# Two residual graph layers with layer normalisation over a dense 4096-node adjacency

A Trainium2 kernel in raw Bass, and a series of changes to it. Each change is traced through the code, then its result is given.

Input features and the running sum are kept transposed in eight blocks of 512 nodes. A first pass forms the layer 0 features block by block: the Tensor engine multiplies float32r high and low parts into `hw_ps`, the Vector and Scalar engines each scale half of the products by `node`, and GpSimd folds the Scalar engine's half. Then, for each of eight rows, eight adjacency tiles are split into `adj_hi` and `adj_lo`, accumulated in `acc_ps`, and followed by bias, relu, residual and normalisation. One row later the normalised features become messages, which are multiplied by distance weights made with Ln and Exp in the ring `wts` and added into `sumT`; a tail normalises `sumT` and stores it. Each engine runs its own program, counted semaphores order them, and later buffers reuse the SBUF and PSUM space of the first pass.

## The reference

~~~python
import numpy as np
import jax
import jax.numpy as jnp
def _softmax(x, axis=-1):
    return jax.nn.softmax(x, axis=axis)
def _gelu(x):
    return jax.nn.gelu(x, approximate=True)
def _silu(x):
    return jax.nn.silu(x)
def _sigmoid(x):
    return jax.nn.sigmoid(x)
def _layernorm(x, axis=-1, eps=1e-05):
    m = jnp.mean(x, axis=axis, keepdims=True)
    v = jnp.var(x, axis=axis, keepdims=True)
    return (x - m) / jnp.sqrt(v + eps)
def _scatter_add(tgt, idx, src, axis=0):
    return tgt.at[idx].add(src)
def _segment_sum(src, seg, n):
    return jax.ops.segment_sum(src, seg, n)
kernel_name = 'mk_adj_resnorm_d2_adj_r2_c0c3eb'
def setup_inputs(seed: int=0):
    np.random.seed(seed)
    _w = jnp.asarray
    def _rec_inputs():
        import jax
        import jax.numpy as jnp
        _gk = jax.random.key(seed)
        x = -8.776e-05 + 1 * jax.random.normal(jax.random.fold_in(_gk, 1), (4096, 128), jnp.float32)
        _a = jax.random.bernoulli(jax.random.fold_in(_gk, 2), 0.000976562, (4096, 4096))
        _a = jnp.logical_or(_a, jnp.eye(4096, dtype=bool))
        _af = _a.astype(jnp.float32)
        _af = _af * jax.random.uniform(jax.random.fold_in(_gk, 3), (4096, 4096), jnp.float32, 0.05, 1)
        adj = _af
        return (x, adj)
    x, adj = _rec_inputs()
    def _L0_gnn_setup():
        import jax, jax.numpy as jnp
        import numpy as np
        N = 10000
        D = 128
        F = 128
        K = F // 8
        key = jax.random.key(seed)
        k1, k2, k3, k4, k5 = jax.random.split(key, 5)
        h = jax.random.normal(k1, (N, D), dtype=jnp.float32)
        adj = jax.random.uniform(k2, (N, N), dtype=jnp.float32)
        W1 = jax.random.normal(k3, (D, K), dtype=jnp.float32) * 0.05
        W2 = jax.random.normal(k4, (K, D, F), dtype=jnp.float32) * 0.05
        b = jax.random.normal(k5, (K, F), dtype=jnp.float32) * 0.05
        return {'h': h, 'adj': adj, 'W1': W1, 'W2': W2, 'b': b}
    _L0_gnn_all = _L0_gnn_setup()
    _L0_gnn_in = {k: v for k, v in _L0_gnn_all.items() if k in ('W1', 'W2', 'b')}
    del _L0_gnn_all
    def _L1_gnn_setup():
        import jax, jax.numpy as jnp
        import numpy as np
        N = 4096
        D = 128
        CUTOFF = 1.0
        MU = 1.0
        SIGMA = 0.5
        def sensitivity(r, mu, sigma):
            return jnp.exp(-(1.0 / r - 1.0 / mu) ** 2 / (2.0 * sigma * sigma))
        key = jax.random.key(seed)
        k_z, k_d, k_w = jax.random.split(key, 3)
        z = jax.random.normal(k_z, (N, D), dtype=jnp.float32)
        dist_matrix = jax.random.uniform(k_d, (N, N), dtype=jnp.float32) * 2.0 + 0.05
        W = jax.random.normal(k_w, (D, D), dtype=jnp.float32)
        B = jnp.zeros((D,), dtype=jnp.float32)
        return {'z': z, 'dist_matrix': dist_matrix, 'W': W, 'B': B}
    _L1_gnn_all = _L1_gnn_setup()
    _L1_gnn_in = {k: v for k, v in _L1_gnn_all.items() if k in ('W', 'B')}
    del _L1_gnn_all
    return {'x': x, 'adj': adj, 'L0_gnn_W1': _L0_gnn_in['W1'], 'L0_gnn_W2': _L0_gnn_in['W2'], 'L0_gnn_b': _L0_gnn_in['b'], 'L1_gnn_W': _L1_gnn_in['W'], 'L1_gnn_B': _L1_gnn_in['B']}
def reference(x, adj, L0_gnn_W1, L0_gnn_W2, L0_gnn_b, L1_gnn_W, L1_gnn_B):
    import jax
    import jax.numpy as jnp
    def _L0_gnn_ref(h, adj, W1, W2, b):
        import jax, jax.numpy as jnp
        import numpy as np
        N = 10000
        D = 128
        F = 128
        K = F // 8
        node = h @ W1
        hw = jnp.einsum('nc,kcf->nkf', h, W2)
        x = jnp.einsum('nk,nkf->nf', node, hw)
        x = adj @ x
        x = x + node @ b
        return jax.nn.relu(x)
    def _L1_gnn_ref(z, dist_matrix, W, B):
        import jax, jax.numpy as jnp
        import numpy as np
        N = 4096
        D = 128
        CUTOFF = 1.0
        MU = 1.0
        SIGMA = 0.5
        def sensitivity(r, mu, sigma):
            return jnp.exp(-(1.0 / r - 1.0 / mu) ** 2 / (2.0 * sigma * sigma))
        msg = z @ W + B
        sens = sensitivity(dist_matrix, MU, SIGMA)
        weights = jnp.where(dist_matrix < CUTOFF, sens, 0.0)
        return weights @ msg
    x = _layernorm(x + _L0_gnn_ref(x, adj, L0_gnn_W1, L0_gnn_W2, L0_gnn_b), axis=-1)
    x = _layernorm(x + _L1_gnn_ref(x, adj, L1_gnn_W, L1_gnn_B), axis=-1)
    return x
_drawn_inputs = setup_inputs
def setup_inputs(seed=0):
    import zlib
    import numpy as np
    out = dict(_drawn_inputs(seed))
    spreads = {'L1_gnn_B': (0.0, 0.592)}
    factors = {}
    for name, (base, spread) in spreads.items():
        noise = np.random.default_rng([zlib.crc32(name.encode()), seed]).standard_normal(out[name].shape)
        drawn = base * np.exp(spread * noise) if base else spread * noise
        out[name] = jnp.asarray(drawn.astype(out[name].dtype))
    for name, factor in factors.items():
        out[name] = (out[name] * factor).astype(out[name].dtype)
    return out
~~~

## The kernel

This version passes the check below.

~~~python
from contextlib import ExitStack
import concourse.bass as bass
from concourse import mybir
F32 = mybir.dt.float32
F32R = mybir.dt.float32r
ALU = mybir.AluOpType
ACT = mybir.ActivationFunctionType
P = 128
CH = 4
BW = CH * P
EPS = 1e-5
TINY = 2.0 ** -60
SCALE_STEP = 0
ACT_ROUNDS = (0, 2, 4, 6)
VECTOR_SPLITS = (0, 1, 2, 3, 4, 5, 6, 7)
RING = 4
LAG = 3
LEAD = 1
SPLIT_LEAD = 3
ROW_LEAD = 5
COL_LEAD = 3
L1_BANKS = 4
EARLY = 5
TAIL_LAG = 2
MEAN_LAG = 1
SQUARE_LAG = 2
SCALE_LAG = 3
def at_least(engine, semaphore, count):
    if not isinstance(count, int) or count > 0:
        engine.wait_ge(semaphore, count)
def block_of(tensor, index):
    return tensor[:, bass.ds(index * BW, BW)]
def gnn_kernel(nc, adjT, xT, W1, W1T, W2, b0, W, B, outT):
    NB = adjT.shape[0]
    K = W1.shape[1]
    D = xT.shape[0]
    N = NB * BW
    KG = CH
    QUARTERS = K // KG
    HALF = CH // 2
    GROUPS = HALF * QUARTERS
    STEPS = HALF * (K + 1)
    FOLDS = HALF * (K.bit_length() - 1)
    assert D == P and xT.shape[1] == N and NB % RING == 0 and NB % 2 == 0
    with ExitStack() as ctx:
        def sb(name, shape, dt=F32, stack=ctx):
            return stack.enter_context(nc.sbuf_tensor(name, shape, dt))
        def psum(name, shape, stack=ctx):
            return stack.enter_context(nc.psum_tensor(name, shape, F32))
        def sem(name):
            return ctx.enter_context(nc.semaphore(name))
        x0_hi = sb("x0_hi", [P, NB * CH, P], F32R)
        x0_lo = sb("x0_lo", [P, NB * CH, P], F32R)
        sumT = sb("sumT", [P, N])
        row_in = sb("row_in", [P, RING, CH, BW])
        col_in = sb("col_in", [P, RING, CH, BW])
        wts = sb("wts", [P, RING, CH, BW])
        x_row = sb("x_row", [P, BW])
        W_sb = sb("W_sb", [P, P])
        W1_sb = sb("W1_sb", [P, K])
        W1T_sb = sb("W1T_sb", [K, P])
        b0_sb = sb("b0_sb", [K, P])
        W1b = sb("W1b", [P, P])
        B_sb = sb("B_sb", [P, CH, P])
        mean_w = sb("mean_w", [P, P])
        node = sb("node", [P, 2, CH, K])
        with ExitStack() as first:
            W2_hi = sb("W2_hi", [P, K, P], F32R, first)
            W2_lo = sb("W2_lo", [P, K, P], F32R, first)
            x_in = sb("x_in", [P, 2, BW], F32, first)
            x_hi = sb("x_hi", [P, 2, BW], F32R, first)
            x_lo = sb("x_lo", [P, 2, BW], F32R, first)
            x0_acc = sb("x0_acc", [P, 2, CH, P], F32, first)
            part_acc = sb("part_acc", [P, HALF, 2, P], F32, first)
            prods = sb("prods", [P, HALF, K, P], F32, first)
        adj_hi = sb("adj_hi", [P, 2, CH, BW], F32R)
        adj_lo = sb("adj_lo", [P, 2, CH, BW], F32R)
        y = sb("y", [P, BW])
        yc = sb("yc", [P, BW])
        sq = sb("sq", [P, BW])
        rstd = sb("rstd", [P, BW])
        x1T = sb("x1T", [P, BW])
        msg = sb("msg", [P, CH, P])
        W2_in = wts[:, 0, :, :].rearrange("p c (k f) -> p (c k) f", f=P)
        sq_f = [row_in[:, s, 0, :] for s in range(2)]
        rstd_f = [row_in[:, s, 1, :] for s in range(2)]
        acc_ps = psum("acc_ps", [P, BW])
        mean_ps = psum("mean_ps", [P, BW])
        node_ps = [acc_ps[:, 0:CH * K], mean_ps[:, 0:CH * K]]
        with ExitStack() as first:
            hw_ps = psum("hw_ps", [P, 2, 2, KG, P], first)
        l1_ps = psum("l1_ps", [P, L1_BANKS, BW])
        var_ps = psum("var_ps", [P, BW])
        msg_ps = psum("msg_ps", [P, CH, P])
        mean_f = [mean_ps[:, :], msg_ps[:, :, :].rearrange("p c f -> p (c f)")]
        var_f = [var_ps[:, :], acc_ps[:, :]]
        const_in = sem("const_in")
        w1_in = sem("w1_in")
        w2_in = sem("w2_in")
        x_in_sem = [sem(f"x_in_{s}") for s in range(2)]
        x_row_in = sem("x_row_in")
        row_tile_in = [sem(f"row_tile_in_{s}") for s in range(RING)]
        col_tile_in = [sem(f"col_tile_in_{s}") for s in range(RING)]
        mean_w_filled = sem("mean_w_filled")
        sum_cleared = sem("sum_cleared")
        w1b_made = sem("w1b_made")
        w1b_copied = sem("w1b_copied")
        w2_hi_made = sem("w2_hi_made")
        w2_lo_made = sem("w2_lo_made")
        x_hi_made = sem("x_hi_made")
        x_lo_made = sem("x_lo_made")
        node_made = sem("node_made")
        node_copied = sem("node_copied")
        hw_made = [sem(f"hw_made_{h}") for h in range(2)]
        prods_made = sem("prods_made")
        fold_step = sem("fold_step")
        sum_step = sem("sum_step")
        x0_hi_made = sem("x0_hi_made")
        x0_lo_made = sem("x0_lo_made")
        adj_hi_made = [sem(f"adj_hi_made_{s}") for s in range(2)]
        adj_lo_made = [sem(f"adj_lo_made_{s}") for s in range(2)]
        row_tile_done = sem("row_tile_done")
        acc_done = sem("acc_done")
        y_made = sem("y_made")
        mean_made = sem("mean_made")
        yc_made = sem("yc_made")
        sq_made = sem("sq_made")
        var_made = sem("var_made")
        ln_var_made = sem("ln_var_made")
        rstd_made = sem("rstd_made")
        x1_made = sem("x1_made")
        x1_added = sem("x1_added")
        msg_made = sem("msg_made")
        msg_copied = sem("msg_copied")
        ln_made = sem("ln_made")
        inv_made = sem("inv_made")
        square_made = sem("square_made")
        exp_made = sem("exp_made")
        wts_made = sem("wts_made")
        col_tile_done = sem("col_tile_done")
        sum_added = sem("sum_added")
        out_made = sem("out_made")
        out_stored = sem("out_stored")
        CONSTS = 4 * 16
        def row_tile_count(r, g):
            return 16 * (NB // RING * r + g // RING + 1)
        def numbered(c, u):
            return NB * c + u, u % RING, u % NB, c + u // NB
        def exists(r, g):
            return not isinstance(r, int) or 0 <= NB * r + g < NB * NB
        def is_early(c, u):
            return isinstance(c, int) and NB * c + u < RING
        def tail_tiles(g):
            if g == LAG - 2:
                return list(range(g - LAG, g - TAIL_LAG + 1))
            return [g - (LAG if g < LAG - 2 else TAIL_LAG)]
        def dve_steps(n):
            return KG * (n + 1) + (n + 1) // QUARTERS
        def lo_count(r, g):
            return NB // 2 * r + g // 2 + 1
        block = ctx.enter_context(nc.Block())
        @block.sync
        def _(sp):
            def load_row_tile(r, g):
                at_least(sp, adj_lo_made[g % 2], lo_count(r, g - RING))
                sp.dma_start(row_in[:, g % RING, :, :], adjT[r + g // NB, g % NB]).then_inc(row_tile_in[g % RING], 16)
            def load_col_tile(c, u):
                t, slot, j, col = numbered(c, u)
                at_least(sp, wts_made, t - RING + 1)
                sp.dma_start(col_in[:, slot, :, :], adjT[j, col]).then_inc(col_tile_in[slot], 16)
            def load_x_row(r):
                at_least(sp, y_made, r)
                sp.dma_start(x_row[:, :], block_of(xT, r)).then_inc(x_row_in, 16)
            def load_x(pair, s):
                g = pair * 2 + s
                at_least(sp, x_lo_made, g - 1)
                at_least(sp, node_made, g - 1)
                sp.dma_start(x_in[:, s, :], block_of(xT, g)).then_inc(x_in_sem[s], 16)
            sp.dma_start(W2_in, W2.rearrange("k c f -> c k f")).then_inc(w2_in, 16)
            load_x(0, 0)
            sp.dma_start(W1_sb[:, :], W1).then_inc(w1_in, 16)
            load_x(0, 1)
            sp.dma_start(W1T_sb[:, :], W1T).then_inc(const_in, 16)
            sp.dma_start(b0_sb[:, :], b0).then_inc(const_in, 16)
            sp.dma_start(W_sb[:, :], W).then_inc(const_in, 16)
            sp.dma_start(B_sb[:, :, :], B).then_inc(const_in, 16)
            load_x_row(0)
            for s in range(2):
                load_x(1, s)
            for g in range(RING):
                load_row_tile(0, g)
                load_col_tile(0, g)
            with sp.Fori(2, NB // 2) as pair:
                for s in range(2):
                    load_x(pair, s)
            for g in range(RING, ROW_LEAD):
                load_row_tile(0, g)
            def loads(r):
                if not isinstance(r, int) or 0 < r < NB:
                    load_x_row(r)
                for g in range(NB):
                    if exists(r, g + ROW_LEAD):
                        load_row_tile(r, g + ROW_LEAD)
                    if exists(r - 1, g + COL_LEAD) and not is_early(r - 1, g + COL_LEAD):
                        load_col_tile(r - 1, g + COL_LEAD)
            for r in (0, 1):
                loads(r)
            with sp.Fori(2, NB - 1) as r:
                loads(r)
            for r in (NB - 1, NB):
                loads(r)
            for j in range(NB):
                sp.wait_ge(out_made, j + 1)
                sp.dma_start(block_of(outT, j), block_of(sumT, j)).then_inc(out_stored, 16)
            sp.wait_ge(out_stored, 16 * NB)
        @block.tensor
        def _(pe):
            def node_product(pair, s):
                g = pair * 2 + s
                pe.wait_ge(x_in_sem[s], 16 * (pair + 1))
                at_least(pe, node_copied, g - 1)
                for c in range(CH):
                    mm = pe.matmul(node_ps[s][:, c * K:(c + 1) * K], x_in[:, s, c * P:(c + 1) * P], W1_sb[:, :],
                                   start=True, stop=True)
                mm.then_inc(node_made, 1)
            def hidden(pair, s):
                g = pair * 2 + s
                pe.wait_ge(x_lo_made, g + 1)
                for n in range(GROUPS):
                    for half in range(2):
                        c = HALF * half + n // QUARTERS
                        q = n % QUARTERS
                        if half == 0:
                            at_least(pe, sum_step, (g - int(n < 2)) * STEPS + dve_steps((n - 2) % GROUPS))
                        else:
                            at_least(pe, prods_made, g * GROUPS + n - 1)
                        out = hw_ps[:, half, n % 2, :, :]
                        nodes = slice(c * P, (c + 1) * P)
                        ks = slice(q * KG, (q + 1) * KG)
                        pe.matmul(out, x_hi[:, s, nodes], W2_hi[:, ks, :], start=True, stop=False)
                        pe.matmul(out, x_hi[:, s, nodes], W2_lo[:, ks, :], start=False, stop=False)
                        pe.matmul(out, x_lo[:, s, nodes], W2_hi[:, ks, :], start=False,
                                  stop=True).then_inc(hw_made[half], 1)
            def first_stage(pair, s):
                if not isinstance(pair, int) or pair * 2 + s + 1 < NB:
                    node_product(pair + s, 1 - s)
                hidden(pair, s)
            def row_tile(r, g):
                if g == 0:
                    at_least(pe, y_made, r)
                if isinstance(r, int) and r == 0:
                    pe.wait_ge(x0_lo_made, g + 1)
                pe.wait_ge(adj_lo_made[g % 2], lo_count(r, g))
                for c in range(CH):
                    k, s = g * CH + c, g % 2
                    pe.matmul(acc_ps[:, :], x0_hi[:, k, :], adj_hi[:, s, c, :], start=(g == 0 and c == 0), stop=False)
                    pe.matmul(acc_ps[:, :], x0_lo[:, k, :], adj_hi[:, s, c, :], start=False, stop=False)
                    mm = pe.matmul(acc_ps[:, :], x0_hi[:, k, :], adj_lo[:, s, c, :], start=False, stop=False)
                mm.then_inc(row_tile_done, 1)
            def node_bias(r):
                pe.wait_ge(x_row_in, 16 * (r + 1))
                if isinstance(r, int) and r == 0:
                    pe.wait_ge(w1b_copied, 1)
                pe.matmul(acc_ps[:, :], W1b[:, :], x_row[:, :], start=False, stop=True).then_inc(acc_done, 1)
            def mean(r):
                pe.wait_ge(y_made, r + 1)
                pe.matmul(mean_ps[:, :], mean_w[:, :], y[:, :], start=True, stop=True).then_inc(mean_made, 1)
            def variance(r):
                pe.wait_ge(sq_made, r + 1)
                pe.matmul(var_ps[:, :], mean_w[:, :], sq[:, :], start=True, stop=True).then_inc(var_made, 1)
            def messages(r):
                pe.wait_ge(x1_made, r + 1)
                for c in range(CH):
                    mm = pe.matmul(msg_ps[:, c, :], x1T[:, c * P:(c + 1) * P], W_sb[:, :], start=True, stop=True)
                mm.then_inc(msg_made, 1)
            def col_tile(c, u):
                t, slot, j, col = numbered(c, u)
                if j == 0:
                    pe.wait_ge(msg_copied, col + 1)
                at_least(pe, sum_added, t - L1_BANKS + 1)
                pe.wait_ge(wts_made, t + 1)
                for k in range(CH):
                    mm = pe.matmul(l1_ps[:, j % L1_BANKS, :], msg[:, k, :], wts[:, slot, k, :],
                                   start=(k == 0), stop=(k == CH - 1))
                mm.then_inc(col_tile_done, 1)
            def row(r):
                before = not isinstance(r, int) or r > 0
                for g in range(NB):
                    if before and g == LAG - 1:
                        messages(r - 1)
                    row_tile(r, g)
                    if g == NB - 1:
                        node_bias(r)
                    if exists(r - 1, g - LAG):
                        col_tile(r - 1, g - LAG)
                    if before and g == 0:
                        variance(r - 1)
                    if g == NB - 1:
                        mean(r)
            def tail(g):
                if g == LAG - 1:
                    messages(NB - 1)
                for u in tail_tiles(g):
                    if u < NB:
                        col_tile(NB - 1, u)
                if g == 0:
                    variance(NB - 1)
                i = g - TAIL_LAG - MEAN_LAG
                if 0 <= i < NB:
                    pe.wait_ge(sum_added, NB * (NB - 1) + i + 1)
                    pe.matmul(mean_f[i % 2], mean_w[:, :], block_of(sumT, i),
                              start=True, stop=True).then_inc(mean_made, 1)
                i = g - TAIL_LAG - SCALE_LAG
                if 0 <= i < NB:
                    pe.wait_ge(sq_made, NB + i + 1)
                    pe.matmul(var_f[i % 2], mean_w[:, :], sq_f[i % 2],
                              start=True, stop=True).then_inc(var_made, 1)
            pe.wait_ge(w1_in, 16)
            node_product(0, 0)
            pe.wait_ge(const_in, CONSTS)
            pe.matmul(var_ps[:, 0:P], W1T_sb[:, :], b0_sb[:, :], start=True, stop=True).then_inc(w1b_made, 1)
            pe.wait_ge(w2_lo_made, 1)
            for s in range(2):
                first_stage(0, s)
            with pe.Fori(1, NB // 2 - 1) as pair:
                for s in range(2):
                    first_stage(pair, s)
            for s in range(2):
                first_stage(NB // 2 - 1, s)
            pe.wait_ge(mean_w_filled, 1)
            for r in (0, 1):
                row(r)
            with pe.Fori(2, NB - 1) as r:
                row(r)
            row(NB - 1)
            for g in range(NB + TAIL_LAG + SCALE_LAG):
                tail(g)
        @block.scalar
        def _(act):
            def copy_node(g, s):
                act.wait_ge(node_made, g + 1)
                at_least(act, sum_step, (g - 1) * STEPS)
                at_least(act, prods_made, (g - 1) * GROUPS)
                act.activation(node[:, s, :, :], node_ps[s].rearrange("p (c k) -> p c k", k=K),
                               ACT.Copy).then_inc(node_copied, 1)
            def first_stage(pair, s):
                g = pair * 2 + s
                if not isinstance(pair, int) or g + 1 < NB:
                    copy_node(g + 1, 1 - s)
                act.wait_ge(node_copied, g + 1)
                for n in range(GROUPS):
                    c2, q = n // QUARTERS, n % QUARTERS
                    act.wait_ge(hw_made[1], g * GROUPS + n + 1)
                    if q == 0:
                        at_least(act, fold_step, (g - 1) * FOLDS + (c2 + 1) * FOLDS // HALF)
                    for kk in range(KG):
                        k = q * KG + kk
                        op = act.activation(prods[:, c2, k, :], hw_ps[:, 1, n % 2, kk, :], ACT.Copy,
                                            scale=node[:, s, HALF + c2, k:k + 1])
                    op.then_inc(prods_made, 1)
            def take_ln(c, u):
                t, slot, _, _ = numbered(c, u)
                act.wait_ge(col_tile_in[slot], 16 * (NB // RING * c + u // RING + 1))
                at_least(act, col_tile_done, t - RING + 1)
                act.activation(wts[:, slot, :, :], col_in[:, slot, :, :], ACT.Ln, bias=TINY).then_inc(ln_made, 1)
            def take_inverse(c, u):
                t, slot, _, _ = numbered(c, u)
                act.wait_ge(ln_made, t + 1)
                act.activation(wts[:, slot, :, :], wts[:, slot, :, :], ACT.Exp, scale=-1.0).then_inc(inv_made, 1)
            def take_exp(c, u):
                t, slot, _, _ = numbered(c, u)
                act.wait_ge(square_made, t + 1)
                act.activation(wts[:, slot, :, :], wts[:, slot, :, :], ACT.Exp, bias=-2.0,
                               scale=-2.0).then_inc(exp_made, 1)
            def round_adj(r, g):
                act.wait_ge(row_tile_in[g % RING], row_tile_count(r, g))
                at_least(act, row_tile_done, NB * r + g - 1)
                act.activation(adj_hi[:, g % 2, :, :], row_in[:, g % RING, :, :],
                               ACT.Copy).then_inc(adj_hi_made[g % 2], 1)
            def square(n, into, centred):
                act.wait_ge(yc_made, n + 1)
                act.activation(into, centred, ACT.Square).then_inc(sq_made, 1)
            def inverse_root(n, into, variance):
                act.wait_ge(var_made, n + 1)
                act.activation(into, variance, ACT.Ln, bias=EPS).then_inc(ln_var_made, 1)
                act.wait_ge(ln_var_made, n + 1)
                act.activation(into, into, ACT.Exp, scale=-0.5).then_inc(rstd_made, 1)
            act.preload_act_table_set("natural_log_exp_and_others")
            copy_node(0, 0)
            for s in range(2):
                first_stage(0, s)
            with act.Fori(1, NB // 2 - 1) as pair:
                for s in range(2):
                    first_stage(pair, s)
            for s in range(2):
                first_stage(NB // 2 - 1, s)
            for half in range(2):
                act.wait_ge(hw_made[half], NB * GROUPS)
            for g in range(SPLIT_LEAD):
                if g in ACT_ROUNDS:
                    round_adj(0, g)
            def row(r):
                before = not isinstance(r, int) or r > 0
                for g in range(NB):
                    c, u = (r - 1, g + LEAD) if before else (0, g + LEAD - EARLY)
                    starts = exists(c, u) and not (before and is_early(c, u))
                    if starts:
                        take_ln(c, u)
                    if before and g == 0:
                        inverse_root(r - 1, rstd[:, :], var_ps[:, :])
                    if starts:
                        take_inverse(c, u)
                    if g == NB - 1:
                        square(r, sq[:, :], yc[:, :])
                    if exists(c, u - 1) and not (before and is_early(c, u)):
                        take_exp(c, u - 1)
                    if exists(r, g + SPLIT_LEAD) and (g + SPLIT_LEAD) % NB in ACT_ROUNDS:
                        round_adj(r, g + SPLIT_LEAD)
            def tail(g):
                u = g + LEAD
                if u < NB:
                    take_ln(NB - 1, u)
                if g == 0:
                    inverse_root(NB - 1, rstd[:, :], var_ps[:, :])
                if u < NB:
                    take_inverse(NB - 1, u)
                if u - 1 < NB:
                    take_exp(NB - 1, u - 1)
                i = g - TAIL_LAG - SCALE_LAG
                if 0 <= i < NB:
                    inverse_root(NB + i, rstd_f[i % 2], var_f[i % 2])
            for r in (0, 1):
                row(r)
            with act.Fori(2, NB - 1) as r:
                row(r)
            row(NB - 1)
            for g in range(NB + TAIL_LAG + SCALE_LAG):
                tail(g)
        @block.vector
        def _(dve):
            def round_x(pair, s):
                g = pair * 2 + s
                dve.wait_ge(x_in_sem[s], 16 * (pair + 1))
                for half in range(2):
                    at_least(dve, hw_made[half], (g - 1) * GROUPS)
                dve.tensor_copy(x_hi[:, s, :], x_in[:, s, :]).then_inc(x_hi_made, 1)
                dve.wait_ge(x_hi_made, g + 1)
                dve.tensor_tensor(x_lo[:, s, :], x_in[:, s, :], x_hi[:, s, :], ALU.subtract).then_inc(x_lo_made, 1)
            def sum_over_k(g, s):
                dve.wait_ge(node_copied, g + 1)
                at_least(dve, x0_lo_made, g - 1)
                for n in range(GROUPS):
                    c, q = n // QUARTERS, n % QUARTERS
                    dve.wait_ge(hw_made[0], g * GROUPS + n + 1)
                    for kk in range(KG):
                        k = q * KG + kk
                        acc = part_acc[:, c, k % 2, :]
                        hw = hw_ps[:, 0, n % 2, kk, :]
                        scale = node[:, s, c, k:k + 1]
                        step = g * STEPS + c * (K + 1) + k
                        if k < 2:
                            dve.tensor_scalar(acc, hw, scale, None, ALU.mult).then_inc(sum_step, 1)
                        else:
                            dve.wait_ge(sum_step, step - 1)
                            dve.scalar_tensor_tensor(out=acc, in0=hw, scalar=scale, in1=acc, op0=ALU.mult,
                                                     op1=ALU.add).then_inc(sum_step, 1)
                    if q == QUARTERS - 1:
                        dve.wait_ge(sum_step, g * STEPS + c * (K + 1) + K)
                        dve.tensor_tensor(x0_acc[:, s, c, :], part_acc[:, c, 0, :], part_acc[:, c, 1, :],
                                          ALU.add).then_inc(sum_step, 1)
            def round_x0(g, s):
                dve.wait_ge(sum_step, (g + 1) * STEPS)
                dve.wait_ge(fold_step, (g + 1) * FOLDS)
                dve.tensor_copy(x0_hi[:, bass.ds(g * CH, CH), :], x0_acc[:, s, :, :]).then_inc(x0_hi_made, 1)
                dve.wait_ge(x0_hi_made, g + 1)
                dve.tensor_tensor(x0_lo[:, bass.ds(g * CH, CH), :], x0_acc[:, s, :, :],
                                  x0_hi[:, bass.ds(g * CH, CH), :], ALU.subtract).then_inc(x0_lo_made, 1)
            def first_stage(pair, s):
                g = pair * 2 + s
                if not isinstance(pair, int) or g + 1 < NB:
                    round_x(pair + s, 1 - s)
                sum_over_k(g, s)
                if not isinstance(pair, int) or g > 0:
                    round_x0(g - 1, 1 - s)
            def mask(c, u):
                t, slot, _, _ = numbered(c, u)
                dve.wait_ge(exp_made, t + 1)
                dve.scalar_tensor_tensor(out=wts[:, slot, :, :].rearrange("p c n -> p (c n)"),
                                         in0=col_in[:, slot, :, :].rearrange("p c n -> p (c n)"), scalar=1.0,
                                         in1=wts[:, slot, :, :].rearrange("p c n -> p (c n)"), op0=ALU.is_lt,
                                         op1=ALU.mult).then_inc(wts_made, 1)
            def take_square(c, u):
                t, slot, _, _ = numbered(c, u)
                dve.wait_ge(inv_made, t + 1)
                w = wts[:, slot, :, :].rearrange("p c n -> p (c n)")
                dve.scalar_tensor_tensor(out=w, in0=w, scalar=2.0, in1=w, op0=ALU.subtract,
                                         op1=ALU.mult).then_inc(square_made, 1)
            def round_adj(r, g):
                dve.wait_ge(row_tile_in[g % RING], row_tile_count(r, g))
                at_least(dve, row_tile_done, NB * r + g - 1)
                dve.tensor_copy(adj_hi[:, g % 2, :, :], row_in[:, g % RING, :, :]).then_inc(adj_hi_made[g % 2], 1)
            def split_adj(r, g):
                dve.wait_ge(adj_hi_made[g % 2], lo_count(r, g))
                dve.tensor_tensor(adj_lo[:, g % 2, :, :], row_in[:, g % RING, :, :], adj_hi[:, g % 2, :, :],
                                  ALU.subtract).then_inc(adj_lo_made[g % 2], 1)
            def residual(r):
                dve.wait_ge(acc_done, r + 1)
                dve.scalar_tensor_tensor(out=y[:, :], in0=acc_ps[:, :], scalar=0.0, in1=x_row[:, :], op0=ALU.max,
                                         op1=ALU.add).then_inc(y_made, 1)
            def centre(r):
                dve.wait_ge(mean_made, r + 1)
                dve.tensor_tensor(yc[:, :], y[:, :], mean_ps[:, :], ALU.subtract).then_inc(yc_made, 1)
            def scale_row(r):
                dve.wait_ge(rstd_made, r + 1)
                dve.tensor_tensor(x1T[:, :], yc[:, :], rstd[:, :], ALU.mult).then_inc(x1_made, 1)
                dve.wait_ge(x1_made, r + 1)
                if isinstance(r, int) and r == 0:
                    dve.wait_ge(sum_cleared, 1)
                at_least(dve, sum_added, r * NB + SCALE_STEP - LAG + 1)
                dve.tensor_tensor(block_of(sumT, r), block_of(sumT, r), x1T[:, :], ALU.add).then_inc(x1_added, 1)
            def copy_messages(r):
                dve.wait_ge(msg_made, r + 1)
                dve.tensor_tensor(msg[:, :, :], msg_ps[:, :, :], B_sb[:, :, :], ALU.add).then_inc(msg_copied, 1)
            def add_part(c, u):
                t, _, j, col = numbered(c, u)
                dve.wait_ge(col_tile_done, t + 1)
                if isinstance(c, int) and c == 0 and u == 0:
                    dve.wait_ge(sum_cleared, 1)
                at_least(dve, x1_added, c + int(u + LAG > SCALE_STEP))
                at_least(dve, sum_added, col * NB)
                dve.tensor_tensor(block_of(sumT, j), l1_ps[:, j % L1_BANKS, :], block_of(sumT, j),
                                  ALU.add).then_inc(sum_added, 1)
            dve.wait_ge(w2_in, 16)
            dve.tensor_copy(W2_hi[:, :, :], W2_in).then_inc(w2_hi_made, 1)
            round_x(0, 0)
            dve.wait_ge(w2_hi_made, 1)
            dve.tensor_tensor(W2_lo[:, :, :], W2_in, W2_hi[:, :, :], ALU.subtract).then_inc(w2_lo_made, 1)
            dve.wait_ge(w1b_made, 1)
            dve.tensor_copy(W1b[:, :], var_ps[:, 0:P]).then_inc(w1b_copied, 1)
            for s in range(2):
                first_stage(0, s)
            with dve.Fori(1, NB // 2 - 1) as pair:
                for s in range(2):
                    first_stage(pair, s)
            for s in range(2):
                first_stage(NB // 2 - 1, s)
            for half in range(2):
                dve.wait_ge(hw_made[half], NB * GROUPS)
            split_adj(0, 0)
            round_adj(0, 1)
            round_x0(NB - 1, 1)
            dve.wait_ge(x0_lo_made, NB)
            split_adj(0, 1)
            def row(r):
                before = not isinstance(r, int) or r > 0
                for g in range(NB):
                    c, u = (r - 1, g + LEAD) if before else (0, g + LEAD - EARLY)
                    if not before and g + 2 < NB and g + 2 in VECTOR_SPLITS:
                        split_adj(r, g + 2)
                    if exists(r - 1, g - LAG):
                        add_part(r - 1, g - LAG)
                    if before and g == LAG - 1:
                        copy_messages(r - 1)
                    if exists(c, u - 2) and not (before and is_early(c, u)):
                        mask(c, u - 2)
                    if g == NB - 1:
                        centre(r)
                    if exists(r, g + SPLIT_LEAD) and (g + SPLIT_LEAD) % NB not in ACT_ROUNDS:
                        round_adj(r, g + SPLIT_LEAD)
                    if g == NB - 2:
                        residual(r)
                    if before and g == SCALE_STEP:
                        scale_row(r - 1)
                    if exists(c, u) and not (before and is_early(c, u)):
                        take_square(c, u)
            def tail(g):
                def add_parts():
                    for u in tail_tiles(g):
                        if u < NB:
                            add_part(NB - 1, u)
                u = g + LEAD
                if u - 2 < NB:
                    mask(NB - 1, u - 2)
                i = g - TAIL_LAG - SQUARE_LAG
                if 0 <= i < NB:
                    dve.wait_ge(mean_made, NB + i + 1)
                    dve.tensor_tensor(block_of(sumT, i), block_of(sumT, i), mean_f[i % 2],
                                      ALU.subtract).then_inc(yc_made, 1)
                if g < TAIL_LAG:
                    add_parts()
                if g == SCALE_STEP:
                    scale_row(NB - 1)
                if g == TAIL_LAG - 1:
                    copy_messages(NB - 1)
                if u < NB:
                    take_square(NB - 1, u)
                if g >= TAIL_LAG:
                    add_parts()
                i = g - TAIL_LAG - SCALE_LAG
                if 0 <= i < NB:
                    dve.wait_ge(rstd_made, NB + i + 1)
                    dve.tensor_tensor(block_of(sumT, i), block_of(sumT, i), rstd_f[i % 2],
                                      ALU.mult).then_inc(out_made, 1)
            for r in (0, 1):
                row(r)
            with dve.Fori(2, NB - 1) as r:
                row(r)
            row(NB - 1)
            for g in range(NB + TAIL_LAG + SCALE_LAG):
                tail(g)
        @block.gpsimd
        def _(pool):
            def fold(g, s):
                at_least(pool, x0_lo_made, g - 1)
                step = g * FOLDS
                for c2 in range(HALF):
                    pool.wait_ge(prods_made, g * GROUPS + (c2 + 1) * QUARTERS)
                    left = K // 2
                    while left:
                        out = x0_acc[:, s, HALF + c2:HALF + c2 + 1, :] if left == 1 else prods[:, c2, 0:left, :]
                        if left < K // 2:
                            pool.wait_ge(fold_step, step)
                        pool.tensor_tensor(out, prods[:, c2, 0:left, :], prods[:, c2, left:2 * left, :],
                                           ALU.add).then_inc(fold_step, 1)
                        step = step + 1
                        left //= 2
            def first_stage(pair, s):
                g = pair * 2 + s
                fold(g, s)
            def split_adj(r, g):
                s = g % 2
                pool.wait_ge(adj_hi_made[s], lo_count(r, g))
                pool.tensor_tensor(adj_lo[:, s, :, :], row_in[:, g % RING, :, :], adj_hi[:, s, :, :],
                                   ALU.subtract).then_inc(adj_lo_made[s], 1)
            pool.memset(mean_w[:, :], 1.0 / D).then_inc(mean_w_filled, 1)
            pool.memset(sumT[:, :], 0.0).then_inc(sum_cleared, 1)
            for s in range(2):
                first_stage(0, s)
            with pool.Fori(1, NB // 2 - 1) as pair:
                for s in range(2):
                    first_stage(pair, s)
            for s in range(2):
                first_stage(NB // 2 - 1, s)
            for g in range(NB):
                if g not in VECTOR_SPLITS:
                    split_adj(0, g)
            with pool.Fori(1, NB) as r:
                for g in range(NB):
                    split_adj(r, g)
            for i in range(NB):
                pool.wait_ge(yc_made, NB + i + 1)
                pool.tensor_tensor(sq_f[i % 2], block_of(sumT, i), block_of(sumT, i), ALU.mult).then_inc(sq_made, 1)
def kernel(x, adj, L0_gnn_W1, L0_gnn_W2, L0_gnn_b, L1_gnn_W, L1_gnn_B):
    import numpy as np
    import concourse.bacc as bacc
    from concourse.bass_utils import run_bass_kernel_spmd
    x, adj, W1, W2, b0, W, B = (np.asarray(a) for a in (x, adj, L0_gnn_W1, L0_gnn_W2, L0_gnn_b, L1_gnn_W, L1_gnn_B))
    n, d = x.shape
    blocks = n // BW
    adjT = adj.reshape(blocks, BW, blocks, CH, P).transpose(0, 2, 4, 3, 1)
    arrays = {
        "adjT": adjT, "xT": x.T, "W1": W1, "W1T": W1.T, "W2": W2, "b0": b0, "W": W,
        "B": np.broadcast_to(B, (P, CH, d)),
    }
    arrays = {f"{name}_dram": np.ascontiguousarray(a) for name, a in arrays.items()}
    nc = bacc.Bacc("TRN2", target_bir_lowering=False, num_devices=1)
    args = [nc.dram_tensor(name, a.shape, mybir.dt.from_np(a.dtype), kind="ExternalInput").ap()
            for name, a in arrays.items()]
    outT = nc.dram_tensor("outT_dram", (d, n), F32, kind="ExternalOutput").ap()
    gnn_kernel(nc, *args, outT)
    result = run_bass_kernel_spmd(nc, [arrays], core_ids=[0])
    return np.ascontiguousarray(result.results[0]["outT_dram"].T)
~~~

## The check

Each version is built for the chip and then run in the instruction-level simulator with its race detector on. The run must end, and the outputs must be finite and agree with the reference within bounds. A version can fail by a data race (a PSUM bank conflict among them), a semaphore race, a deadlock, NaN or inf, wrong values, a read of memory that it has not written, or a refusal by the build. The simulator fills memory that was never written with NaN and refuses most reads of bytes that still belong to an earlier tile.

## Change 1, to the kernel above

~~~diff
--- before.py
+++ after.py
@@ -259,8 +259,6 @@
                 mm.then_inc(row_tile_done, 1)
             def node_bias(r):
                 pe.wait_ge(x_row_in, 16 * (r + 1))
-                if isinstance(r, int) and r == 0:
-                    pe.wait_ge(w1b_copied, 1)
                 pe.matmul(acc_ps[:, :], W1b[:, :], x_row[:, :], start=False, stop=True).then_inc(acc_done, 1)
             def mean(r):
                 pe.wait_ge(y_made, r + 1)
~~~

The change removes from `node_bias` the Tensor engine's wait on `w1b_copied` that preceded the first read of `W1b`. Two things are to be checked: whether the Vector engine's copy into `W1b` is ordered before `node_bias(0)` reads it by the waits that remain, and whether that copy's read of `var_ps` is ordered before `variance(0)` overwrites the same bank.

The Vector engine issues `dve.tensor_copy(W1b[:, :], var_ps[:, 0:P])` before its first `first_stage`, and `round_x0(NB - 1, 1)` hundreds of operations later on the same in-order queue. In `row(0)` the Tensor engine reaches `node_bias(0)` at g = 7, after `row_tile(0, 7)` has waited on `pe.wait_ge(x0_lo_made, g + 1)`. That needs 8 increments, and the eighth comes from `round_x0(NB - 1, 1)`. `W1b` is complete before the matmul reads it.

`var_ps` has bank 6 to itself, behind `acc_ps`, `mean_ps` and four banks shared by `hw_ps` and `l1_ps`. Its next writer, `variance(0)`, stands in `row(1)` at g = 0 behind `pe.wait_ge(sq_made, r + 1)`. The first `sq_made` comes from the Scalar engine's `square`, which waits for `yc_made` from `centre(0)`, a Vector operation far behind the copy. The copy's read has ended before the bank is overwritten.

Verdict: it passes the check.

Result: the version passed the check.

## Change 2, to the kernel above

~~~diff
--- before.py
+++ after.py
@@ -21,6 +21,7 @@
 COL_LEAD = 3
 L1_BANKS = 4
 EARLY = 5
+HW_BANKS = (4, 2)
 TAIL_LAG = 2
 MEAN_LAG = 1
 SQUARE_LAG = 2
@@ -41,7 +42,7 @@
     GROUPS = HALF * QUARTERS
     STEPS = HALF * (K + 1)
     FOLDS = HALF * (K.bit_length() - 1)
-    assert D == P and xT.shape[1] == N and NB % RING == 0 and NB % 2 == 0
+    assert GROUPS % HW_BANKS[0] == 0 and GROUPS % HW_BANKS[1] == 0 and D == P and xT.shape[1] == N and NB % RING == 0 and NB % 2 == 0
     with ExitStack() as ctx:
         def sb(name, shape, dt=F32, stack=ctx):
             return stack.enter_context(nc.sbuf_tensor(name, shape, dt))
@@ -87,8 +88,9 @@
         acc_ps = psum("acc_ps", [P, BW])
         mean_ps = psum("mean_ps", [P, BW])
         node_ps = [acc_ps[:, 0:CH * K], mean_ps[:, 0:CH * K]]
+        w1b_ps = mean_ps[:, CH * K:CH * K + P]
         with ExitStack() as first:
-            hw_ps = psum("hw_ps", [P, 2, 2, KG, P], first)
+            hw_ps = [psum(f"hw_ps_{half}", [P, banks, KG, P], first) for half, banks in enumerate(HW_BANKS)]
         l1_ps = psum("l1_ps", [P, L1_BANKS, BW])
         var_ps = psum("var_ps", [P, BW])
         msg_ps = psum("msg_ps", [P, CH, P])
@@ -230,11 +232,12 @@
                     for half in range(2):
                         c = HALF * half + n // QUARTERS
                         q = n % QUARTERS
+                        banks = HW_BANKS[half]
                         if half == 0:
-                            at_least(pe, sum_step, (g - int(n < 2)) * STEPS + dve_steps((n - 2) % GROUPS))
+                            at_least(pe, sum_step, (g - int(n < banks)) * STEPS + dve_steps((n - banks) % GROUPS))
                         else:
-                            at_least(pe, prods_made, g * GROUPS + n - 1)
-                        out = hw_ps[:, half, n % 2, :, :]
+                            at_least(pe, prods_made, g * GROUPS + n + 1 - banks)
+                        out = hw_ps[half][:, n % banks, :, :]
                         nodes = slice(c * P, (c + 1) * P)
                         ks = slice(q * KG, (q + 1) * KG)
                         pe.matmul(out, x_hi[:, s, nodes], W2_hi[:, ks, :], start=True, stop=False)
@@ -318,8 +321,9 @@
             pe.wait_ge(w1_in, 16)
             node_product(0, 0)
             pe.wait_ge(const_in, CONSTS)
-            pe.matmul(var_ps[:, 0:P], W1T_sb[:, :], b0_sb[:, :], start=True, stop=True).then_inc(w1b_made, 1)
+            pe.matmul(w1b_ps, W1T_sb[:, :], b0_sb[:, :], start=True, stop=True).then_inc(w1b_made, 1)
             pe.wait_ge(w2_lo_made, 1)
+            pe.wait_ge(w1b_copied, 1)
             for s in range(2):
                 first_stage(0, s)
             with pe.Fori(1, NB // 2 - 1) as pair:
@@ -355,7 +359,7 @@
                         at_least(act, fold_step, (g - 1) * FOLDS + (c2 + 1) * FOLDS // HALF)
                     for kk in range(KG):
                         k = q * KG + kk
-                        op = act.activation(prods[:, c2, k, :], hw_ps[:, 1, n % 2, kk, :], ACT.Copy,
+                        op = act.activation(prods[:, c2, k, :], hw_ps[1][:, n % HW_BANKS[1], kk, :], ACT.Copy,
                                             scale=node[:, s, HALF + c2, k:k + 1])
                     op.then_inc(prods_made, 1)
             def take_ln(c, u):
@@ -455,7 +459,7 @@
                     for kk in range(KG):
                         k = q * KG + kk
                         acc = part_acc[:, c, k % 2, :]
-                        hw = hw_ps[:, 0, n % 2, kk, :]
+                        hw = hw_ps[0][:, n % HW_BANKS[0], kk, :]
                         scale = node[:, s, c, k:k + 1]
                         step = g * STEPS + c * (K + 1) + k
                         if k < 2:
@@ -536,7 +540,7 @@
             dve.wait_ge(w2_hi_made, 1)
             dve.tensor_tensor(W2_lo[:, :, :], W2_in, W2_hi[:, :, :], ALU.subtract).then_inc(w2_lo_made, 1)
             dve.wait_ge(w1b_made, 1)
-            dve.tensor_copy(W1b[:, :], var_ps[:, 0:P]).then_inc(w1b_copied, 1)
+            dve.tensor_copy(W1b[:, :], w1b_ps).then_inc(w1b_copied, 1)
             for s in range(2):
                 first_stage(0, s)
             with dve.Fori(1, NB // 2 - 1) as pair:
~~~

The change gives `hw_ps` four banks for one half and two for the other, and moves the `W1b` product from `var_ps` to `w1b_ps` inside `mean_ps`. Two things are to be checked: whether the `sum_step` and `prods_made` counts in `hidden` cover the last reads of each bank rewritten, and whether all `hw_ps` reads end before `l1_ps`, `var_ps` and `msg_ps` are written over them.

`hw_ps[0]` uses bank `n % 4`. With STEPS = 34, the `sum_step` waits for n = 4 to 7 are 34g + 4, 8, 12 and 17, the totals after groups 0 to 3 of the same block. For n = 0 to 3 they are 34(g - 1) + 21, 25, 29 and 34, the totals after groups 4 to 7 of the block before. `hw_ps[1]` uses bank `n % 2` and waits for `prods_made` of 8g + n - 1, reached when group n - 2 is finished. Each count covers the last read of the bank rewritten.

`hw_ps[0]` holds banks 2 to 5, later `l1_ps`; `hw_ps[1]` holds banks 6 and 7, later `var_ps` and `msg_ps`. These three are first written in `row(1)`. Before that, `row_tile(0, 7)` waits for `x0_lo_made` of 8, and that `round_x0` waits for `sum_step` of 272 and `fold_step` of 64, whose last fold waits for `prods_made` of 64. All reads have ended by then. The moved product is safe too: `pe.wait_ge(w1b_copied, 1)` precedes the next write to `mean_ps`.

Verdict: it passes the check.

Result: the version passed the check.

## Change 3, on top of change 2

~~~diff
--- before.py
+++ after.py
@@ -42,7 +42,7 @@
     GROUPS = HALF * QUARTERS
     STEPS = HALF * (K + 1)
     FOLDS = HALF * (K.bit_length() - 1)
-    assert GROUPS % HW_BANKS[0] == 0 and GROUPS % HW_BANKS[1] == 0 and D == P and xT.shape[1] == N and NB % RING == 0 and NB % 2 == 0
+    assert D == P and xT.shape[1] == N and NB % RING == 0 and NB % 2 == 0
     with ExitStack() as ctx:
         def sb(name, shape, dt=F32, stack=ctx):
             return stack.enter_context(nc.sbuf_tensor(name, shape, dt))
@@ -262,8 +262,6 @@
                 mm.then_inc(row_tile_done, 1)
             def node_bias(r):
                 pe.wait_ge(x_row_in, 16 * (r + 1))
-                if isinstance(r, int) and r == 0:
-                    pe.wait_ge(w1b_copied, 1)
                 pe.matmul(acc_ps[:, :], W1b[:, :], x_row[:, :], start=False, stop=True).then_inc(acc_done, 1)
             def mean(r):
                 pe.wait_ge(y_made, r + 1)
~~~

The change drops the divisibility terms on `HW_BANKS` from the assertion and removes the wait on `w1b_copied` from `node_bias`. Two things are to be checked: whether the Tensor engine's wait on `w1b_copied` ahead of `first_stage` orders the write of `W1b` before `node_bias(0)` reads it, and whether `GROUPS` is a multiple of both `HW_BANKS` entries at the sizes that run.

The Tensor engine's program has `pe.wait_ge(w1b_copied, 1)` directly after `pe.wait_ge(w2_lo_made, 1)` and ahead of every `first_stage`. The semaphore's one increment is attached to `dve.tensor_copy(W1b[:, :], w1b_ps)`, the single write of `W1b`, and an increment attached to an engine instruction fires when it completes. `node_bias(0)` belongs to `row(0)`, which follows all `first_stage` calls in the same program. The copy has therefore landed before the matmul in `node_bias(0)` is issued. The earlier wait is satisfiable, because the matmul that raises `w1b_made` is issued before it.

K is `W1.shape[1]`, which the reference sets to 128 // 8 = 16. With KG = CH = 4, QUARTERS is 4, HALF is 2 and GROUPS is 8. Both 8 % 4 and 8 % 2 are 0, so the dropped terms were true and emitted no instruction. Bank `n % banks` for n below `banks` was thus last used by group n + 8 - banks of the previous block, the group that the counts in `hidden` name.

Verdict: it passes the check.

Result: the version passed the check.

## Change 4, on top of change 2

~~~diff
--- before.py
+++ after.py
@@ -323,7 +323,6 @@
             pe.wait_ge(const_in, CONSTS)
             pe.matmul(w1b_ps, W1T_sb[:, :], b0_sb[:, :], start=True, stop=True).then_inc(w1b_made, 1)
             pe.wait_ge(w2_lo_made, 1)
-            pe.wait_ge(w1b_copied, 1)
             for s in range(2):
                 first_stage(0, s)
             with pe.Fori(1, NB // 2 - 1) as pair:
~~~

The change removes the Tensor engine's wait on `w1b_copied` between the wait on `w2_lo_made` and the first `first_stage`. Two things are to be checked: whether the wait left in `node_bias` orders the write of `W1b` before its read, and whether the Vector engine's read of `w1b_ps` is ordered before `node_product` writes `node_ps[1]` in the same bank of `mean_ps`.

In `node_bias`, `pe.wait_ge(w1b_copied, 1)` still stands for r = 0 ahead of the matmul that reads `W1b`. Its one increment is attached to the copy into `W1b`, so that SBUF write precedes its read.

`mean_ps` is [128, 512] in F32, 2048 bytes per partition, which is one bank. `w1b_ps` is its columns 64 to 191 and `node_ps[1]` its columns 0 to 63. The Tensor engine passes `pe.wait_ge(w2_lo_made, 1)`, raised by the Vector operation just before the copy, and `first_stage(0, 0)` calls `node_product(0, 1)`. There g = 1: the wait on `x_in_sem[s]` counts only a load, and `at_least(pe, node_copied, g - 1)` has count 0 and emits no wait. The matmul into `node_ps[1]` can run while the Vector engine is still reading `w1b_ps`. The columns are disjoint, but the Trainium skill's page "PSUM — Partial Sum Buffer" makes two engines in one bank and quadrant at once a collision, which can corrupt what the copy reads.

Verdict: it fails with a data race.

Result: the version failed with a data race.

~~~text
PsumBankConflict: PSUM bank conflict (core 0): PE WRITE(mean_ps) and the earlier DVE READ(mean_ps) both use PSUM bank 1, partitions 0-31, and nothing orders them: the earlier instruction is DVE instruction #5 and engine PE is only synchronized with DVE instructions through #4. Two engines may not access one 2048-byte PSUM bank within the same 32-partition quadrant at the same time, reads included and whether or not their bytes overlap (here partitions 0-127 on DVE and 0-127 on PE): the bank is one single-ported RAM per partition and the hardware does not arbitrate. On trn2 the NEFF runs to completion and NRT reports TRAINIUM_NC_ERROR_TYPE_PSUM_COLLISION (NRT_EXEC_COMPLETED_WITH_ERR, code 1004), a colliding read can return corrupted data and a colliding Activation or DVE write is mostly dropped; measured for every pairing of a PE write, an Activation read or write and a DVE read or write in one block, clean across quadrants and across banks. Order the two with a semaphore wait, or put them on different banks. (neuron-cc's scheduler fences such pairs, in a pass concourse does not run; Tile serializes the accesses to each PSUM bank.)
[cut]
~~~

## Change 5, on top of change 3

~~~diff
--- before.py
+++ after.py
@@ -42,7 +42,7 @@
     GROUPS = HALF * QUARTERS
     STEPS = HALF * (K + 1)
     FOLDS = HALF * (K.bit_length() - 1)
-    assert D == P and xT.shape[1] == N and NB % RING == 0 and NB % 2 == 0
+    assert GROUPS % HW_BANKS[0] == 0 and GROUPS % HW_BANKS[1] == 0 and D == P and xT.shape[1] == N and NB % RING == 0 and NB % 2 == 0
     with ExitStack() as ctx:
         def sb(name, shape, dt=F32, stack=ctx):
             return stack.enter_context(nc.sbuf_tensor(name, shape, dt))
@@ -538,7 +538,7 @@
             dve.wait_ge(w2_hi_made, 1)
             dve.tensor_tensor(W2_lo[:, :, :], W2_in, W2_hi[:, :, :], ALU.subtract).then_inc(w2_lo_made, 1)
             dve.wait_ge(w1b_made, 1)
-            dve.tensor_copy(W1b[:, :], w1b_ps).then_inc(w1b_copied, 1)
+            dve.tensor_copy(W1b[:, :], var_ps[:, 0:P]).then_inc(w1b_copied, 1)
             for s in range(2):
                 first_stage(0, s)
             with dve.Fori(1, NB // 2 - 1) as pair:
~~~

The change restores the `HW_BANKS` assertion and makes the Vector engine copy `W1b` from `var_ps[:, 0:P]` instead of `w1b_ps`. Two things are to be checked: whether the product signalled by `w1b_made` lies in the columns of `var_ps` that the copy reads, and whether that read is ordered before `hidden` writes the bank of `hw_ps[1]` that shares its place with `var_ps`.

The product is `pe.matmul(w1b_ps, W1T_sb[:, :], b0_sb[:, :], start=True, stop=True).then_inc(w1b_made, 1)`, and `w1b_ps` is `mean_ps[:, CH * K:CH * K + P]`, columns 64 to 191 of bank 1. `var_ps` is bank 6, behind `acc_ps`, `mean_ps` and the four banks of `l1_ps`. When `w1b_made` reaches 1, the Tensor engine has written `acc_ps` through `node_product(0, 0)` and `mean_ps` through this product. The product does not lie in the columns that the copy reads.

Bank 6 is also the first bank of `hw_ps[1]`. `hidden` writes it from inside `first_stage`, which stands behind `pe.wait_ge(w1b_copied, 1)`, the completion of the copy itself. The read is thus ordered before that write, and `variance(0)` in `row(1)` comes later still. This same order leaves bank 6 unfilled when the copy reads columns 0 to 127. The restored assertion holds, since GROUPS is 8. The copy reads PSUM that the kernel has not written, and on a chip `W1b` would receive leftover data.

Verdict: it reads memory that it has not written, or goes out of bounds.

Result: the version read memory that it had not written, or went out of bounds.

~~~text
RuntimeError: Attempt to read data for psum tensor var_ps (id: 6) accessed memory that's uninitialized
~~~
